# A change to a kernel

A Trainium2 kernel in Tile for eight cores. Each change is traced through the code before it is run; then its result is given, and at the end why.

## The inputs

From the reference program:

~~~python
kernel_name = 'mk_metaformer_d1_conv_nchw128_r4_de9199'
_drawn_inputs = setup_float32
def setup_float32(seed: int=0):
    np.random.seed(seed)
    _w = jnp.asarray
    def _rec_inputs():
        import jax
        import jax.numpy as jnp
        _gk = jax.random.key(0)
        x = -7.109e-05 + 0.9999 * jax.random.normal(jax.random.fold_in(_gk, 1), (8, 32, 64, 64), jnp.float32)
        return x
    x = _rec_inputs()
    def _L0_conv_setup():
        import jax, jax.numpy as jnp
        import numpy as np
        HEADS = 4
        DIM_HEAD = 32
        LN_EPS = 1e-05
        key = jax.random.key(0)
        k1, k2, k3 = jax.random.split(key, 3)
        B, C, T, F = (8, 32, 64, 64)
        hidden = HEADS * DIM_HEAD
        x = jax.random.normal(k1, (B, C, T, F), dtype=jnp.float32)
        w_qkv = jax.random.normal(k2, (hidden * 3, C), dtype=jnp.float32) * (1.0 / np.sqrt(C))
        b_qkv = jnp.zeros((hidden * 3,), dtype=jnp.float32)
        w_out = jax.random.normal(k3, (C, hidden), dtype=jnp.float32) * (1.0 / np.sqrt(hidden))
        b_out = jnp.zeros((C,), dtype=jnp.float32)
        g_ln = jnp.ones((C,), dtype=jnp.float32)
        return {'x': x, 'w_qkv': w_qkv, 'b_qkv': b_qkv, 'w_out': w_out, 'b_out': b_out, 'g_ln': g_ln}
    _L0_conv_all = _L0_conv_setup()
    _L0_conv_in = {k: v for k, v in _L0_conv_all.items() if k in ('w_qkv', 'b_qkv', 'w_out', 'b_out', 'g_ln')}
    del _L0_conv_all
    def _L0_ffn_setup():
        import jax, jax.numpy as jnp
        import numpy as np
        B, N, D, C, E, K = (8, 2048, 32, 32, 8, 2)
        key = jax.random.key(0)
        k0, k1, k2 = jax.random.split(key, 3)
        x = jax.random.normal(k0, (B, N, D), dtype=jnp.float32)
        router_w = jax.random.normal(k1, (D, E), dtype=jnp.float32) * 0.05
        router_b = jnp.zeros((E,), dtype=jnp.float32)
        expert_w = jax.random.normal(k2, (E, D, C), dtype=jnp.float32) * (1.0 / np.sqrt(D))
        expert_b = jnp.zeros((E, C), dtype=jnp.float32)
        return {'x': x, 'router_w': router_w, 'router_b': router_b, 'expert_w': expert_w, 'expert_b': expert_b}
    _L0_ffn_all = _L0_ffn_setup()
    _L0_ffn_in = {k: v for k, v in _L0_ffn_all.items() if k in ('router_w', 'router_b', 'expert_w', 'expert_b')}
    del _L0_ffn_all
    return {'x': x, 'L0_conv_w_qkv': _L0_conv_in['w_qkv'], 'L0_conv_b_qkv': _L0_conv_in['b_qkv'], 'L0_conv_w_out': _L0_conv_in['w_out'], 'L0_conv_b_out': _L0_conv_in['b_out'], 'L0_conv_g_ln': _L0_conv_in['g_ln'], 'L0_ffn_router_w': _L0_ffn_in['router_w'], 'L0_ffn_router_b': _L0_ffn_in['router_b'], 'L0_ffn_expert_w': _L0_ffn_in['expert_w'], 'L0_ffn_expert_b': _L0_ffn_in['expert_b']}
def setup_float32(seed=0):
    import zlib
    import numpy as np
    out = dict(_drawn_inputs(seed))
    spreads = {'L0_conv_b_qkv': (0.0, 2.0),
     'L0_conv_b_out': (0.0, 0.1),
     'L0_conv_g_ln': (1.0, 0.2),
     'L0_ffn_router_b': (0.0, 0.1),
     'L0_ffn_expert_b': (0.0, 0.1)}
    factors = {'L0_conv_w_qkv': 8.0, 'L0_conv_w_out': 8.0}
    for name, (base, spread) in spreads.items():
        noise = np.random.default_rng([zlib.crc32(name.encode()), seed]).standard_normal(out[name].shape)
        drawn = base * np.exp(spread * noise) if base else spread * noise
        out[name] = jnp.asarray(drawn.astype(out[name].dtype))
    for name, factor in factors.items():
        out[name] = (out[name] * factor).astype(out[name].dtype)
    return out
def setup_inputs():
    return {k: jnp.asarray(v).astype(jnp.bfloat16) for k, v in setup_float32(0).items()}
~~~

## The kernel

This version passes the check below.

~~~python
import numpy as np
import ml_dtypes
import concourse.bass as bass
from concourse import mybir
from concourse.libnrt import logical_to_physical_core_id, PhysicalAddress
from concourse.replica_groups import get_dma_mask_from_physical
F32 = mybir.dt.float32
F32R = mybir.dt.float32r
BF = mybir.dt.bfloat16
I32 = mybir.dt.int32
ACT = mybir.ActivationFunctionType
ALU = mybir.AluOpType
AX = mybir.AxisListType
ENG = mybir.EngineType
LN_EXP_SET = 6
NORM2_LIMIT = 160.0
def input_shard_spec():
    return {"x": (("core_a", "core_b", "hbm"), None, None, None)}
def kernel(tc, ins, outs):
    nc = tc.nc
    x_d = ins["x"]
    wqkv, bqkv = ins["L0_conv_w_qkv"], ins["L0_conv_b_qkv"]
    wout, bout, gln = ins["L0_conv_w_out"], ins["L0_conv_b_out"], ins["L0_conv_g_ln"]
    rw, rb = ins["L0_ffn_router_w"], ins["L0_ffn_router_b"]
    ew, eb = ins["L0_ffn_expert_w"], ins["L0_ffn_expert_b"]
    out = outs[0]
    p = np.arange(128)
    eye = np.eye(128)
    bdg = (p[:, None] // 32 == p[None, :] // 32).astype(np.float64)
    cen = eye - bdg / 32.0
    gm = (p[:, None] // 32 == np.arange(4)[None, :]).astype(np.float64)
    z = np.zeros((128, 44))
    for i in range(44):
        if i % 16 >= 12:
            z[:, i] = gm[:, i % 16 - 12]
    last = (p % 32 == 31).astype(np.float64)[:, None]
    sel = np.zeros((128, 4, 128))
    for t in range(4):
        for g in range(4):
            sel[32 * g + 4 * t + p // 32, t, p] = 1.0
    coef = np.ones((128, 2, 33))
    coef[:, 0, 32], coef[:, 1, 32] = 6.0 / 38.4, 0.0
    perm = ((p[:, None] % 32) * 4 + p[:, None] // 32 == p[None, :]).astype(np.float64)
    egm = (p[:, None] // 8 == np.arange(4)[None, :]).astype(np.float64)
    consts = np.concatenate([cen, bdg / 32.0, eye, gm, z, last, coef.reshape(128, 66), egm, perm], axis=1)
    NCB = consts.shape[1]
    cb_d = nc.inline_tensor(consts.astype(ml_dtypes.bfloat16), name="cst_b")
    se_d = nc.inline_tensor(sel.reshape(128, 512).astype(ml_dtypes.bfloat16), name="cst_e")
    with tc.sbuf_pool(name="per", bufs=1) as P, tc.sbuf_pool(name="wk", bufs=3) as W, \
            tc.psum_pool(name="pa", bufs=2) as PA, tc.psum_pool(name="pb", bufs=3) as PB, \
            tc.psum_pool(name="pc", bufs=1) as PC:
        nc.scalar.add_instruction(mybir.InstLoadActFuncSet(
            name=nc.get_next_instruction_name(), act_func_set_id=LN_EXP_SET, ins=[], outs=[]))
        wz = P.tile([128, 512], BF, name="wz")
        nc.vector.memset(wz[:], 0.0)
        xv = x_d[:, :, :, :].rearrange("b c (g t) f -> (b g) c (t f)", g=4)
        x = P.tile([128, 1024], BF, name="x")
        cb = P.tile([128, NCB], BF, name="cb")
        nc.sync.dma_start(out=x[:, 0:512], in_=xv[:, :, 0:512])
        nc.scalar.dma_start(out=cb[:], in_=cb_d[:, :])
        wb3 = P.tile([128, 3, 33], BF, name="wb3")
        nc.sync.dma_start(out=x[:, 512:1024], in_=xv[:, :, 512:1024])
        nc.scalar.dma_start(out=wb3[:, :, 0:32], in_=wqkv[:, :].rearrange("(s p) c -> p s c", s=3))
        nc.sync.dma_start(out=wb3[:, :, 32:33], in_=bqkv[:].rearrange("(s p) -> p s", s=3).unsqueeze(2))
        won = P.tile([32, 128], BF, name="won")
        nc.sync.dma_start(out=won[:], in_=wout[:, :])
        sel = P.tile([128, 4, 128], BF, name="sel")
        nc.sync.dma_start(out=sel[:].rearrange("p a b -> p (a b)"), in_=se_d[:, :])
        cenb, bdgb, ident = (cb[:, 128 * i:128 * i + 128] for i in range(3))
        gmb, zb, lastb = cb[:, 384:388], cb[:, 388:432], cb[:, 432:433]
        coef = cb[:, 433:499].rearrange("p (s c) -> p s c", s=2)
        egmb, permb = cb[0:32, 499:503], cb[:, 503:631]
        bog = P.tile([128, 2], BF, name="bog")
        nc.sync.dma_start(out=bog[:, 0:1], in_=bout[:].unsqueeze(0).unsqueeze(2).to_broadcast([4, 32, 1]))
        nc.sync.dma_start(out=bog[:, 1:2], in_=gln[:].unsqueeze(0).unsqueeze(2).to_broadcast([4, 32, 1]))
        rwr = P.tile([128, 8], BF, name="rwr")
        nc.sync.dma_start(out=rwr[:], in_=rw[:, :].unsqueeze(0).to_broadcast([4, 32, 8]))
        rbt = P.tile([128, 8], BF, name="rbt")
        nc.sync.dma_start(out=rbt[:], in_=rb[:].unsqueeze(0).to_broadcast([128, 8]))
        ebr = P.tile([32, 32], BF, name="ebr")
        nc.sync.dma_start(out=ebr[:], in_=eb[:, :].unsqueeze(0).to_broadcast([4, 8, 32]))
        ewr = P.tile([128, 8, 32], BF, name="ewr")
        for g in range(4):
            nc.gpsimd.dma_start(out=ewr[32 * g:32 * g + 32, :, :], in_=ew[:, :, :].rearrange("e d c -> d e c"))
        eps1 = P.tile([128, 1], F32, name="eps1")
        nc.vector.memset(eps1[:], 1e-6)
        eps2 = P.tile([128, 1], F32, name="eps2")
        nc.vector.memset(eps2[:], 1e-5)
        onec = P.tile([128, 1], BF, name="onec")
        nc.vector.memset(onec[:], 1.0)
        xt = P.tile([128, 32, 32], BF, name="xt")
        nc.gpsimd.memset(xt[:, :, 31:32], 1.0)
        order = tc.manual_schedule(engines={ENG.PE, ENG.Activation, ENG.DVE})
        order.__enter__()
        def warm(wd, n):
            for _ in range(n):
                nc.tensor.matmul(wd, wz[:, 0:128], wz[:, 0:wd.shape[-1]], start=True, stop=True)
        wd = PC.tile([128, 512], F32, name="pt")
        warm(wd[:], 5)
        xl = P.tile([128, 1024], BF, name="xl")
        wT = P.tile([128, 2, 128], BF, name="wT")
        wr = P.tile([128, 2, 4, 32], BF, name="wr")
        halves = [slice(0, 512), slice(512, 1024)]
        parts = [slice(0, 256), slice(256, 512), slice(512, 1024)]
        sq = P.tile([128, 1024], BF, name="sq")
        xcs = [PB.tile([128, 512], F32, name="b") for _ in range(3)]
        vas = [PA.tile([128, 512], F32, name="a") for _ in range(2)]
        lns = [P.tile([128, q.stop - q.start], F32, name="ln1%d" % q.start) for q in parts]
        rss = [P.tile([128, q.stop - q.start], F32, name="rs1%d" % q.start) for q in parts]
        def ln_1(i):
            nc.scalar.activation(lns[i][:], vas[i][:, 0:parts[i].stop - parts[i].start], ACT.Ln, bias=eps1[:, 0:1])
        def exp_1(i):
            nc.scalar.activation(rss[i][:], lns[i][:], ACT.Exp, scale=-0.5)
        def mul_1(i):
            nc.vector.tensor_tensor(xl[:, parts[i]], xcs[i][:, 0:parts[i].stop - parts[i].start], rss[i][:], ALU.mult)
        for i in range(2):
            nc.tensor.matmul(xcs[i][:, 0:256], cenb, x[:, parts[i]], start=True, stop=True)
            nc.scalar.activation(sq[:, parts[i]], xcs[i][:, 0:256], ACT.Square)
        nc.tensor.matmul(xcs[2][:], cenb, x[:, parts[2]], start=True, stop=True)
        for i in range(2):
            nc.tensor.matmul(vas[i][:, 0:256], bdgb, sq[:, parts[i]], start=True, stop=True)
        ln_1(0)
        ln_1(1)
        exp_1(0)
        exp_1(1)
        nc.vector.tensor_copy(wr[:], wb3[:, 0:2, 0:32].unsqueeze(2).to_broadcast([128, 2, 4, 32]))
        tp = PC.tile([128, 288], BF, name="pt")
        wtp = tp[:, 256:288]
        for i in range(2):
            nc.tensor.transpose(tp[:, 128 * i:128 * i + 128], wr[:, i].rearrange("p g c -> p (g c)"), ident)
        xcb = P.tile([128, 512], BF, name="xcb")
        nc.vector.tensor_copy(xcb[:], xcs[2][:])
        nc.vector.tensor_tensor(sq[:, parts[2]], xcb[:], xcb[:], ALU.mult)
        vas.append(PA.tile([128, 512], F32, name="a"))
        nc.tensor.transpose(wtp, won[:], ident[0:32, 0:32])
        nc.tensor.matmul(vas[2][:], bdgb, sq[:, parts[2]], start=True, stop=True)
        ln_1(2)
        exp_1(2)
        mul_1(0)
        nc.vector.tensor_copy(wT[:].rearrange("p a b -> p (a b)"), tp[:, 0:256])
        mul_1(1)
        bqf = P.tile([128, 1], F32, name="bqf")
        nc.vector.tensor_copy(bqf[:], wb3[:, 0, 32:33])
        wqT, wkT = wT[:, 0, :], wT[:, 1, :]
        bocg = P.tile([128, 1], F32, name="bocg")
        boc = bocg[:, 0:1]
        glf = P.tile([128, 1], F32, name="glf")
        wvr = P.tile([128, 4, 32], BF, name="wvr")
        gx = P.tile([128, 4, 33], BF, name="gx")
        nc.gpsimd.tensor_copy(gx[:, :, 32:33], lastb.unsqueeze(1).to_broadcast([128, 4, 1]))
        nc.gpsimd.tensor_tensor(wvr[:, :, 0:31], wb3[:, 2, 0:31].unsqueeze(1).to_broadcast([128, 4, 31]),
                                wb3[:, 2, 31:32].unsqueeze(1).to_broadcast([128, 4, 31]), ALU.subtract)
        nc.gpsimd.tensor_copy(wvr[:, :, 31:32], wb3[:, 2, 32:33].unsqueeze(1).to_broadcast([128, 4, 1]))
        nc.gpsimd.tensor_copy(glf[:], bog[:, 1:2])
        rww = P.tile([128, 288], BF, name="rww")
        nc.gpsimd.tensor_tensor(rww[:, 0:32].rearrange("p (g e) -> p g e", g=4), rwr[:].unsqueeze(1).to_broadcast([128, 4, 8]),
                                gmb.unsqueeze(2).to_broadcast([128, 4, 8]), ALU.mult)
        nc.gpsimd.tensor_copy(rww[:, 32:288].rearrange("p (o e) -> p o e", e=8), ewr[:].rearrange("p e o -> p o e"))
        cgr = P.tile([128, 128], F32R, name="cgr")
        nc.gpsimd.tensor_scalar(cgr[:], cenb, glf[:, 0:1], None, ALU.mult)
        gmn = P.tile([128, 4], BF, name="gmn")
        nc.gpsimd.tensor_scalar(gmn[:], gmb, 1.0 / 32.0, None, ALU.mult)
        dgr = P.tile([128, 128], F32R, name="dgr")
        nc.gpsimd.tensor_scalar(dgr[:], permb, glf[:, 0:1], None, ALU.mult)
        ebd = P.tile([32, 32, 4], BF, name="ebd")
        nc.gpsimd.tensor_tensor(ebd[:], ebr[:].unsqueeze(2).to_broadcast([32, 32, 4]),
                                egmb.unsqueeze(1).to_broadcast([32, 32, 4]), ALU.mult)
        cwx = P.tile([128, 288], BF, name="cwx")
        cwl = P.tile([128, 32], BF, name="cwl")
        cwt = P.tile([128, 288], F32R, name="cwt")
        qe = P.tile([128, 4, 1024], BF, name="qe")
        qn = P.tile([128, 4, 1024], BF, name="qn")
        pts = P.tile([128, 128], BF, name="pts")
        wos = P.tile([128, 1], F32, name="wos")
        woc = P.tile([128, 32], F32, name="woc")
        wom = P.tile([128, 4, 32], BF, name="wom")
        rk = P.tile([128, 1], F32, name="rk")
        mo = P.tile([128, 32], BF, name="mo")
        def grp(g):
            return slice(32 * g, 32 * g + 32)
        def q_exp(h, g2):
            s = halves[h]
            qc = PA.tile([128, 2, 512], F32, name="a")
            for i in range(2):
                g = 2 * g2 + i
                nc.tensor.matmul(qc[:, i, :], wqT[grp(g), :], xl[grp(g), s], start=True, stop=True)
            nc.scalar.activation(qe[:, 2 * g2:2 * g2 + 2, s], qc[:], ACT.Exp, bias=bqf[:, 0:1])
        def q_sums(h):
            sp = (PC.tile([128, 128], F32, name="pt") if h else PB.tile([128, 128], F32, name="b"))
            for t in range(4):
                for g in range(4):
                    nc.tensor.matmul(sp[grp(g), :], zb[:, 12 - 4 * t:44 - 4 * t],
                                     qe[:, g, 512 * h + 128 * t:512 * h + 128 * t + 128], start=t == 0, stop=t == 3)
            return sp
        def q_ln(sp):
            lq = W.tile([128, 128], F32, name="lq")
            nc.scalar.activation(lq[:], sp[:], ACT.Ln)
            return lq
        def q_recip(lq):
            rq = W.tile([128, 128], BF, name="rq")
            nc.scalar.activation(rq[:], lq[:], ACT.Exp, scale=-1.0)
            return rq
        def q_spread(g2, rq):
            rp = PA.tile([128, 2, 512], F32, name="a")
            for t in range(4):
                for i in range(2):
                    g = 2 * g2 + i
                    nc.tensor.matmul(rp[:, i, 128 * t:128 * t + 128], sel[grp(g), t, :], rq[grp(g), :], start=True, stop=True)
            return rp
        def q_spread1(g2, rq):
            rp = [PB.tile([128, 512], F32, name="b") for _ in range(2)]
            for t in range(4):
                for i in range(2):
                    g = 2 * g2 + i
                    nc.tensor.matmul(rp[i][:, 128 * t:128 * t + 128], sel[grp(g), t, :], rq[grp(g), :], start=True, stop=True)
            return rp
        def q_norm1(h, g, rp):
            nc.vector.tensor_tensor(qn[:, g, halves[h]], rp[:], qe[:, g, halves[h]], ALU.mult)
        def q_norm(h, g, rp):
            nc.vector.tensor_tensor(qn[:, g, halves[h]], rp[:, g % 2, :], qe[:, g, halves[h]], ALU.mult)
        def k_exp(hh, g2):
            kp = PA.tile([128, 2, 4, 128], F32, name="a")
            for t in range(4):
                b = 128 * (4 * hh + t)
                for i in range(2):
                    g = 2 * g2 + i
                    nc.tensor.matmul(kp[:, i, t, :], xl[grp(g), b:b + 128], wkT[grp(g), :], start=True, stop=True)
            ke = W.tile([128, 2, 4, 128], BF, name="ke")
            nc.scalar.activation(ke[:], kp[:], ACT.Exp)
            return ke
        def k_sums(pt, hh, g2, ke):
            for t in range(4):
                for i in range(2):
                    j = (2 * t + i) % 4
                    first = hh == 0 and g2 == 0 and t < 2
                    end = hh == 1 and g2 == 1 and t >= 2
                    nc.tensor.matmul(pt[grp(j), 0:128], xt[:, 16 * hh + 4 * t + 2 * g2 + i, :], ke[:, i, t, :], start=first, stop=end)
        wsq = P.tile([128, 2, 33], BF, name="wsq")
        wsf = P.tile([128, 2, 33], F32, name="wsf")
        wn2 = P.tile([128, 2], F32, name="wn2")
        bad = P.tile([128, 2], BF, name="bad")
        flag = P.tile([1, 1], I32, name="flag")
        def bound():
            nc.vector.tensor_tensor(wsq[:], wb3[:, 0:2, :], coef, ALU.mult)
            nc.vector.tensor_tensor(wsf[:], wsq[:], wb3[:, 0:2, :], ALU.mult)
            nc.vector.reduce_sum(wn2[:], wsf[:], AX.X)
            nc.vector.tensor_scalar(bad[:], wn2[:], NORM2_LIMIT, None, ALU.is_ge)
        def bound_pe():
            bdp = PB.tile([1, 1], F32, name="b")
            nc.tensor.matmul(bdp[:], onec[:], bad[:, 0:1], start=True, stop=False)
            nc.tensor.matmul(bdp[:], onec[:], bad[:, 1:2], start=False, stop=True)
            nc.vector.tensor_scalar(flag[:], bdp[:], 0.0, None, ALU.is_gt)
        def shifted_attention():
            wbd = P.tile([128, 2, 4, 128], BF, name="wbd")
            for i in range(2):
                nc.vector.tensor_tensor(wbd[:, i], wT[:, i].unsqueeze(1).to_broadcast([128, 4, 128]),
                                        gmb.unsqueeze(2).to_broadcast([128, 4, 128]), ALU.mult)
            wqb, wkb = (wbd[:, i].rearrange("p g m -> p (g m)") for i in range(2))
            ones = P.tile([128, 128], BF, name="ones")
            nc.vector.memset(ones[:], 1.0)
            mk8 = P.tile([128, 8], F32, name="mk8")
            for g in range(4):
                for h in range(2):
                    kc = PB.tile([128, 512], F32, name="b")
                    nc.tensor.matmul(kc[:], wbd[:, 1, g, :], xl[:, halves[h]], start=True, stop=True)
                    nc.vector.reduce_max(mk8[:, 2 * g + h:2 * g + h + 1], kc[:], AX.X)
            mk = P.tile([128, 1], BF, name="mk")
            nc.vector.reduce_max(mk[:], mk8[:], AX.X)
            mkp = PB.tile([1, 128], F32, name="b")
            nc.tensor.matmul(mkp[:], mk[:], ident, start=True, stop=True)
            nmk = P.tile([128, 128], BF, name="nmk")
            nc.vector.memset(nmk[:], 0.0)
            nc.vector.tensor_scalar(nmk[0:1, :], mkp[:], -1.0, None, ALU.mult)
            bqp = PB.tile([1, 128], BF, name="b")
            nc.tensor.transpose(bqp[:], wb3[:, 0, 32:33], ident)
            bqr = P.tile([128, 128], BF, name="bqr")
            nc.vector.memset(bqr[:], 0.0)
            nc.vector.tensor_copy(bqr[0:1, :], bqp[:])
            mq = P.tile([128, 8, 16], BF, name="mq")
            nmq = P.tile([128, 1024], BF, name="nmq")
            nc.vector.memset(nmq[:], 0.0)
            for t in range(8):
                qp = PB.tile([128, 512], F32, name="b")
                nc.tensor.matmul(qp[:], ones[:], bqr[:].unsqueeze(1).to_broadcast([128, 4, 128]), start=True, stop=False)
                nc.tensor.matmul(qp[:], xl[:, 128 * t:128 * t + 128], wqb, start=False, stop=True)
                nc.vector.reduce_max(mq[:, t, :], qp[:].rearrange("p (a d) -> p a d", d=32), AX.X)
            for h in range(2):
                mqp = PB.tile([16, 512], BF, name="b")
                for t in range(4):
                    nc.tensor.transpose(mqp[:, 128 * t:128 * t + 128], mq[:, 4 * h + t, :], ident)
                nc.vector.tensor_scalar(nmq[0:16, halves[h]], mqp[:], -1.0, None, ALU.mult)
            for h in range(2):
                for g in range(4):
                    qc = PB.tile([128, 512], F32, name="b")
                    nc.tensor.matmul(qc[:], sel[:, g, :], nmq[:, halves[h]], start=True, stop=False)
                    nc.tensor.matmul(qc[:], wbd[:, 0, g, :], xl[:, halves[h]], start=False, stop=True)
                    nc.scalar.activation(qe[:, g, halves[h]], qc[:], ACT.Exp, bias=bqf[:, 0:1])
            sp = PB.tile([128, 512], F32, name="b")
            for g in range(4):
                nc.tensor.matmul(sp[grp(g), :], zb[:, 12:44], qe[:, g, halves[0]], start=True, stop=True)
            rf = P.tile([128, 512], F32, name="rf")
            nc.vector.tensor_scalar(rf[:], sp[:], 0.5, None, ALU.max)
            nc.scalar.activation(rf[:], rf[:], ACT.Ln)
            rq = P.tile([128, 512], BF, name="rq5")
            nc.scalar.activation(rq[:], rf[:], ACT.Exp, scale=-1.0)
            for g in range(4):
                rp = PB.tile([128, 512], F32, name="b")
                nc.tensor.matmul(rp[:], sel[grp(g), 0, :], rq[grp(g), :], start=True, stop=True)
                nc.vector.tensor_tensor(qn[:, g, halves[0]], rp[:], qe[:, g, halves[0]], ALU.mult)
            pp = PC.tile([128, 512], F32, name="pt")
            for t in range(8):
                kp = PB.tile([128, 512], F32, name="b")
                nc.tensor.matmul(kp[:], ones[:], nmk[:].unsqueeze(1).to_broadcast([128, 4, 128]), start=True, stop=False)
                nc.tensor.matmul(kp[:], xl[:, 128 * t:128 * t + 128], wkb, start=False, stop=True)
                ke = W.tile([128, 512], BF, name="kes")
                nc.scalar.activation(ke[:], kp[:], ACT.Exp)
                nc.tensor.matmul(pp[:], xt[:, 4 * t:4 * t + 4, :].rearrange("p g c -> p (g c)"), ke[:], start=t == 0, stop=t == 7)
            for j in range(4):
                nc.vector.tensor_copy(pts[grp(j), :], pp[grp(j), 128 * j:128 * j + 128])
        def m_chain():
            mp = PB.tile([128, 33], F32, name="b")
            for h in range(4):
                nc.tensor.matmul(mp[grp(h), :], pts[:, grp(h)], gx[:, h, :], start=True, stop=True)
            nc.vector.reciprocal(rk[:], mp[:, 32:33])
            nc.vector.tensor_scalar(mo[:], mp[:, 0:32], rk[:, 0:1], None, ALU.mult)
        def forms():
            gxp = PB.tile([128, 128], F32, name="b")
            nc.tensor.matmul(gxp[:], wvr[:].rearrange("p j c -> p (j c)"), wom[:].rearrange("p h c -> p (h c)"), start=True, stop=True)
            nc.vector.tensor_copy(gx[:, :, 0:32], gxp[:].rearrange("p (h c) -> p h c", h=4))
            cwp = PB.tile([128, 288], F32, name="b")
            nc.tensor.matmul(cwp[:], cenb, rww[:], start=True, stop=True)
            nc.vector.tensor_copy(cwx[:], cwp[:])
            nc.vector.tensor_tensor(cwl[:], cwp[:, 0:32], cwx[:, 0:32], ALU.subtract)
            nc.vector.tensor_scalar(cwt[:], cwp[:], glf[:, 0:1], None, ALU.mult)
            bp = PB.tile([128, 1], F32, name="b")
            nc.tensor.matmul(bp[:], cenb, bog[:, 0:1], start=True, stop=True)
            nc.vector.tensor_copy(bocg[:, 0:1], bp[:])
        def attention():
            ke00 = k_exp(0, 0)
            forms()
            ke01 = k_exp(0, 1)
            sp = q_sums(0)
            lq = q_ln(sp)
            rq = q_recip(lq)
            pt = PC.tile([128, 512], F32, name="pt")
            ke10 = k_exp(1, 0)
            k_sums(pt, 0, 0, ke00)
            ke11 = k_exp(1, 1)
            ra, rb = q_spread1(0, rq)
            k_sums(pt, 0, 1, ke01)
            q_norm1(0, 0, ra)
            q_exp(1, 0)
            q_norm1(0, 1, rb)
            ra, rb = q_spread1(1, rq)
            k_sums(pt, 1, 0, ke10)
            q_norm1(0, 2, ra)
            q_exp(1, 1)
            k_sums(pt, 1, 1, ke11)
            nc.vector.tensor_copy(pts[:], pt[:, 0:128])
            q_norm1(0, 3, rb)
            m_chain()
        bound()
        q_exp(0, 0)
        nc.vector.reduce_sum(wos[:], wtp, AX.X)
        nc.vector.tensor_scalar(wos[:], wos[:], -1.0 / 32.0, None, ALU.mult)
        nc.vector.tensor_scalar(woc[:], wtp, wos[:, 0:1], 32.0 ** -0.5 / 4096.0, ALU.add, ALU.mult)
        nc.vector.tensor_tensor(wom[:], woc[:].unsqueeze(1).to_broadcast([128, 4, 32]),
                                gmb.unsqueeze(2).to_broadcast([128, 4, 32]), ALU.mult)
        bound_pe()
        mul_1(2)
        q_exp(0, 1)
        xtp = PC.tile([128, 32, 32], BF, name="pt")
        for t in range(4):
            nc.tensor.transpose(xtp[:, 4 * t:4 * t + 4, :].rearrange("p g c -> p (g c)"), xl[:, 128 * t:128 * t + 128], ident)
        nc.vector.tensor_copy(xt[:, 0:16, 0:31], xtp[:, 0:16, 0:31])
        for t in range(4, 8):
            nc.tensor.transpose(xtp[:, 4 * t:4 * t + 4, :].rearrange("p g c -> p (g c)"), xl[:, 128 * t:128 * t + 128], ident)
        need = nc.values_load(flag[0:1, 0:1], engines=(ENG.PE, ENG.Activation, ENG.DVE), min_val=0, max_val=1)
        nc.vector.tensor_copy(xt[:, 16:32, 0:31], xtp[:, 16:32, 0:31])
        with tc.If(need, preferred_fallthrough_block=False) as cmp:
            shifted_attention()
            forms()
            m_chain()
        with cmp.Else():
            attention()
        tmp = P.tile([128, 1024], F32R, name="tmp")
        gT = P.tile([32, 1024], BF, name="gT")
        ys = P.tile([128, 8, 1024], BF, name="ys")
        zt = P.tile([128, 8, 1024], BF, name="zt")
        G = [128, 4, 4, 8]
        class Half:
            def __init__(self, h, eng):
                self.h, self.s, self.eng = h, halves[h], eng
            def proj(self):
                self.op = PB.tile([128, 512], F32, name="b")
                for g in range(4):
                    nc.tensor.matmul(self.op[grp(g), :], mo[:], qn[:, g, self.s], start=True, stop=True)
            def square2(self):
                self.sq2 = W.tile([128, 512], BF, name="sq2")
                nc.scalar.activation(self.sq2[:], self.op[:], ACT.Square, bias=boc)
            def var2(self):
                self.va = PB.tile([128, 512], F32, name="b")
                nc.tensor.matmul(self.va[:], bdgb, self.sq2[:], start=True, stop=True)
            def ln2(self):
                self.ln = W.tile([128, 512], F32, name="ln512")
                nc.scalar.activation(self.ln[:], self.va[:], ACT.Ln, bias=eps2[:, 0:1])
            def exp2(self):
                self.rs = W.tile([128, 512], F32, name="rs512")
                nc.scalar.activation(self.rs[:], self.ln[:], ACT.Exp, scale=-0.5)
            def norm2(self):
                nc.vector.scalar_tensor_tensor(tmp[:, self.s], self.op[:], boc, self.rs[:], ALU.add, ALU.mult)
            def center(self):
                self.tc = PB.tile([128, 512], F32, name="b")
                nc.tensor.matmul(self.tc[:], cenb, x[:, self.s], start=True, stop=False)
            def center_tmp(self):
                nc.tensor.matmul(self.tc[:], cgr[:], tmp[:, self.s], start=False, stop=True)
            def square3(self):
                self.sq3 = W.tile([128, 512], BF, name="sq3")
                nc.scalar.activation(self.sq3[:], self.tc[:], ACT.Square)
            def logits(self):
                self.lv = PC.tile([128, 4, 36], F32, name="pt")
                for t in range(4):
                    c = slice(512 * self.h + 128 * t, 512 * self.h + 128 * t + 128)
                    nc.tensor.matmul(self.lv[:, t, 0:32], x[:, c], cwx[:, 0:32], start=True, stop=False)
                    nc.tensor.matmul(self.lv[:, t, 0:32], x[:, c], cwl[:], start=False, stop=False)
                    nc.tensor.matmul(self.lv[:, t, 0:32], tmp[:, c], cwt[:, 0:32], start=False, stop=True)
            def var3(self):
                for t in range(4):
                    nc.tensor.matmul(self.lv[:, t, 32:36], self.sq3[:, 128 * t:128 * t + 128], gmn[:], start=True, stop=True)
            def dev3(self):
                l3 = W.tile([128, 4, 4], F32, name="l3")
                nc.scalar.activation(l3[:], self.lv[:, :, 32:36], ACT.Ln, bias=eps2[:, 0:1])
                self.r3 = W.tile([128, 4, 4], F32, name="r3")
                nc.scalar.activation(self.r3[:], l3[:], ACT.Exp, scale=-0.5)
            def experts(self, u):
                y = [PA.tile([128, 2, 2, 256], F32, name="a") for _ in range(2)]
                for k in range(2):
                    for g in range(4):
                        b = 512 * self.h + 128 * (2 * u + k)
                        nc.tensor.matmul(y[g // 2][:, g % 2, k, :], x[grp(g), b:b + 128], cwx[grp(g), 32:288], start=True, stop=False)
                    for g in range(4):
                        b = 512 * self.h + 128 * (2 * u + k)
                        nc.tensor.matmul(y[g // 2][:, g % 2, k, :], tmp[grp(g), b:b + 128], cwt[grp(g), 32:288], start=False, stop=True)
                return y
            def copy(self, u, g2, y):
                k = 4 * self.h + 2 * u
                nc.scalar.copy(ys[:, k:k + 2].rearrange("p t (g c) -> p g t c", g=4)[:, 2 * g2:2 * g2 + 2], y[:])
            def scores(self):
                lr = W.tile(G, F32, name="lr")
                nc.vector.tensor_tensor(lr[:], self.lv[:, :, 0:32].rearrange("p t (g e) -> p t g e", e=8),
                                        self.r3[:].unsqueeze(3).to_broadcast(G), ALU.mult)
                self.lg = W.tile(G, F32, name="lg")
                nc.vector.tensor_tensor(self.lg[:], lr[:], rbt[:].unsqueeze(1).unsqueeze(2).to_broadcast(G), ALU.add)
            def tops(self):
                self.mx = W.tile([128, 4, 4, 8], F32, name="mx")
                for t in range(4):
                    for g in range(4):
                        nc.vector.max(self.mx[:, t, g, :], self.lg[:, t, g, :])
            def shifted(self):
                m1, m2 = self.mx[:, :, :, 0:1], self.mx[:, :, :, 1:2]
                self.dd = W.tile([128, 4, 4, 9], F32, name="dd")
                nc.vector.tensor_tensor(self.dd[:, :, :, 8:9], m2, m1, ALU.subtract)
                nc.vector.tensor_tensor(self.dd[:, :, :, 0:8], self.lg[:], m1.to_broadcast(G), ALU.subtract)
                self.k2 = W.tile(G, F32, name="k2")
                nc.vector.tensor_tensor(self.k2[:], self.lg[:], m2.to_broadcast(G), ALU.is_ge)
            def exps(self):
                self.ex = W.tile([128, 4, 4, 9], F32, name="ex")
                nc.scalar.activation(self.ex[:], self.dd[:], ACT.Exp)
            def gates(self):
                dn = W.tile([128, 4, 4], F32, name="dn")
                nc.vector.tensor_scalar(dn[:], self.ex[:, :, :, 8], 1.0, None, ALU.add)
                em = W.tile(G, F32, name="em")
                self.eng.tensor_tensor(em[:], self.ex[:, :, :, 0:8], self.k2[:], ALU.mult)
                nc.vector.reciprocal(dn[:], dn[:])
                dr = W.tile([128, 4, 4], F32, name="dr")
                nc.vector.tensor_tensor(dr[:], dn[:], self.r3[:], ALU.mult)
                self.gr = W.tile(G, BF, name="gr")
                nc.vector.tensor_tensor(self.gr[:], em[:], dr[:].unsqueeze(3).to_broadcast(G), ALU.mult)
                self.gt = W.tile(G, BF, name="gt")
                self.eng.tensor_tensor(self.gt[:], em[:], dn[:].unsqueeze(3).to_broadcast(G), ALU.mult)
            def times(self, t, eng):
                k = 4 * self.h + t
                eng.tensor_tensor(zt[:, k, :].rearrange("p (o g e) -> p g o e", g=4, e=8),
                                  ys[:, k, :].rearrange("p (g o e) -> p g o e", g=4, e=8),
                                  self.gr[:, t].unsqueeze(2).to_broadcast([128, 4, 32, 8]), ALU.mult)
            def turn_pe(self):
                self.gtp = PC.tile([32, 512], BF, name="pt")
                for t in range(4):
                    nc.tensor.transpose(self.gtp[:, 128 * t:128 * t + 128], self.gt[:, t].rearrange("p g e -> p (g e)"), ident)
            def turn_copy(self):
                nc.scalar.copy(gT[:, self.s], self.gtp[:])
        class Chunk:
            def __init__(self, s):
                self.s, self.w = s, s.stop - s.start
            def residual(self):
                self.fp = PB.tile([128, self.w], F32, name="b")
                nc.tensor.matmul(self.fp[:], permb, x[:, self.s], start=True, stop=False)
                nc.tensor.matmul(self.fp[:], dgr[:], tmp[:, self.s], start=False, stop=False)
            def bias(self, last=False):
                nc.tensor.matmul(self.fp[:], ebd[:].rearrange("p c g -> p (c g)"), gT[:, self.s], start=False, stop=last)
            def add(self, i, last=False):
                k = self.s.start // 128 + i
                for e in range(8):
                    nc.tensor.matmul(self.fp[:, 128 * i:128 * i + 128], zt[:, k, :].rearrange("p (m e) -> p m e", e=8)[:, :, e],
                                     ident, start=False, stop=last and e == 7)
            def finish(self):
                f = own[:, self.s]
                nc.scalar.copy(f, self.fp[:])
                return f
        chunks = [slice(256 * i, 256 * i + 256) for i in range(4)]
        own = P.tile([128, 1024], BF, name="own")
        recv = [P.tile([128, 8, c.stop - c.start], BF, name="recv%d" % c.start) for c in chunks]
        A, B = Half(0, nc.gpsimd), Half(1, nc.vector)
        C = [Chunk(c) for c in chunks]
        wd = PB.tile([128, 256], F32, name="b")
        def idle(n):
            warm(wd[:], n)
        A.proj()
        A.square2()
        sp = q_sums(1)
        idle(3)
        lq = q_ln(sp)
        rq = q_recip(lq)
        A.var2()
        A.ln2()
        A.exp2()
        r0 = q_spread(0, rq)
        A.center()
        r1 = q_spread(1, rq)
        q_norm(1, 0, r0)
        idle(5)
        A.norm2()
        A.center_tmp()
        A.square3()
        A.logits()
        q_norm(1, 1, r0)
        q_norm(1, 2, r1)
        q_norm(1, 3, r1)
        idle(2)
        A.var3()
        A.dev3()
        idle(2)
        B.proj()
        A.scores()
        B.square2()
        y0 = A.experts(0)
        A.tops()
        idle(2)
        B.var2()
        B.ln2()
        A.copy(0, 0, y0[0])
        B.center()
        A.shifted()
        idle(9)
        A.exps()
        B.exp2()
        A.copy(0, 1, y0[1])
        A.gates()
        B.norm2()
        B.center_tmp()
        B.square3()
        B.logits()
        B.var3()
        B.dev3()
        y1 = A.experts(1)
        A.times(0, nc.vector)
        A.times(1, nc.vector)
        A.copy(1, 0, y1[0])
        A.copy(1, 1, y1[1])
        A.turn_pe()
        A.times(2, nc.gpsimd)
        C[0].residual()
        C[0].add(0)
        B.scores()
        B.tops()
        y0 = B.experts(0)
        C[0].add(1)
        B.shifted()
        B.exps()
        B.copy(0, 0, y0[0])
        A.turn_copy()
        B.copy(0, 1, y0[1])
        A.times(3, nc.vector)
        C[0].bias(True)
        fin = [C[0].finish()]
        y1 = B.experts(1)
        C[1].residual()
        C[1].bias()
        C[1].add(1)
        B.gates()
        B.times(0, nc.vector)
        C[1].add(0, True)
        B.copy(1, 0, y1[0])
        B.times(1, nc.vector)
        B.copy(1, 1, y1[1])
        B.turn_pe()
        fin.append(C[1].finish())
        C[2].residual()
        C[2].add(0)
        B.turn_copy()
        B.times(2, nc.vector)
        C[2].add(1)
        C[2].bias(True)
        B.times(3, nc.vector)
        C[3].residual()
        C[3].bias()
        C[3].add(0)
        fin.append(C[2].finish())
        C[3].add(1, True)
        fin.append(C[3].finish())
        order.__exit__(None, None, None)
        pid = nc.sync.partition_id()
        with tc.collective(replica_groups=[list(range(8))], shared_outs=[r[:] for r in recv], sems=len(chunks)) as cc:
            for arm in tc.SwitchCoreId([ENG.Pool], n=128):
                rank = arm.logical % 8
                base = arm.logical - rank
                me = arm.pa.phys
                if rank:
                    to = logical_to_physical_core_id(base)
                    pa = PhysicalAddress.from_phys(to)
                    for i in range(len(chunks)):
                        cc.remote_dma(recv[i][:, rank, :], fin[i], remote_sem=cc.sems[i], pid=pa.pnc,
                                      routing_id=pa.rid, dma_engine_mask=get_dma_mask_from_physical(me, to))
                else:
                    n = sum(bin(get_dma_mask_from_physical(logical_to_physical_core_id(base + r), me)).count("1")
                            for r in range(1, 8))
                    cc.wait_entry_barrier(synchronizes=[r[:] for r in recv])
                    for i in range(len(chunks)):
                        cc.wait_inc(cc.sems[i], n, acquire=[recv[i][:]])
        ov = out[:, :, :, :].rearrange("b c t f -> b (c t f)").rearrange("b (p j) -> p b j", p=128)
        with tc.If(pid == 0):
            for i, s in enumerate(chunks):
                nc.sync.dma_start(out=ov[:, 1:8, s], in_=recv[i][:, 1:8, :])
                if i % 2:
                    s2 = slice(chunks[i - 1].start, s.stop)
                    nc.sync.dma_start(out=ov[:, 0, s2], in_=own[:, s2])
~~~

## The check

Each version is built for the chip and then run in the instruction-level simulator with its race detector on. The run must end, and the outputs must be finite and agree with the reference within bounds. A version can fail by a data race, a semaphore race, a deadlock, NaN or inf, wrong values, a read of memory that it has not written, or a refusal by the build. The simulator fills memory that was never written with NaN and refuses most reads of bytes that still belong to an earlier tile. Tile gives a tile its slot at its first write; tiles of one tag take their slots in the order in which the code first writes them, while other ready work may be reordered; a deadlock over slots is found when the kernel is built. The race detector takes semaphore waits and drains, with what follows from them, as order. Queue order serves between TensorE's matmuls and transposes, except in the row-tile case below; on another engine it does not order a compute instruction's write after an earlier compute instruction's read, whatever the distance. It also counts as data races, when nothing orders them, two engines on one PSUM bank and 32-partition quadrant, reads included; two matmuls from different row tiles of one tiling mode into one bank and quadrant; and two Pool instructions in which different Q7 cores both read or both write the same 16 partitions, the cores being counted from each operand's start partition. A wait on an engine's compute instruction covers its earlier compute instructions. Most reads of SBUF or PSUM bytes last written under another tensor's name are refused, padding included.

## Change 1, to the kernel above

~~~diff
--- before.py
+++ after.py
@@ -95,8 +95,8 @@
         def warm(wd, n):
             for _ in range(n):
                 nc.tensor.matmul(wd, wz[:, 0:128], wz[:, 0:wd.shape[-1]], start=True, stop=True)
-        wd = PC.tile([128, 512], F32, name="pt")
-        warm(wd[:], 5)
+        wd0 = PC.tile([128, 512], F32, name="pt")
+        warm(wd0[:], 5)
         xl = P.tile([128, 1024], BF, name="xl")
         wT = P.tile([128, 2, 128], BF, name="wT")
         wr = P.tile([128, 2, 4, 32], BF, name="wr")
@@ -335,54 +335,59 @@
             bp = PB.tile([128, 1], F32, name="b")
             nc.tensor.matmul(bp[:], cenb, bog[:, 0:1], start=True, stop=True)
             nc.vector.tensor_copy(bocg[:, 0:1], bp[:])
-        def attention():
-            ke00 = k_exp(0, 0)
-            forms()
+        def attention(ke00):
             ke01 = k_exp(0, 1)
             sp = q_sums(0)
             lq = q_ln(sp)
             rq = q_recip(lq)
+            forms()
             pt = PC.tile([128, 512], F32, name="pt")
+            k_sums(pt, 0, 0, ke00)
             ke10 = k_exp(1, 0)
-            k_sums(pt, 0, 0, ke00)
+            ra, rb = q_spread1(0, rq)
             ke11 = k_exp(1, 1)
-            ra, rb = q_spread1(0, rq)
             k_sums(pt, 0, 1, ke01)
             q_norm1(0, 0, ra)
             q_exp(1, 0)
             q_norm1(0, 1, rb)
-            ra, rb = q_spread1(1, rq)
             k_sums(pt, 1, 0, ke10)
-            q_norm1(0, 2, ra)
             q_exp(1, 1)
             k_sums(pt, 1, 1, ke11)
+            ra, rb = q_spread1(1, rq)
             nc.vector.tensor_copy(pts[:], pt[:, 0:128])
+            q_norm1(0, 2, ra)
             q_norm1(0, 3, rb)
             m_chain()
+        wd = PB.tile([128, 256], F32, name="b")
+        def idle(n):
+            warm(wd[:], n)
         bound()
+        idle(5)
         q_exp(0, 0)
+        idle(6)
+        mul_1(2)
+        q_exp(0, 1)
+        bound_pe()
         nc.vector.reduce_sum(wos[:], wtp, AX.X)
         nc.vector.tensor_scalar(wos[:], wos[:], -1.0 / 32.0, None, ALU.mult)
         nc.vector.tensor_scalar(woc[:], wtp, wos[:, 0:1], 32.0 ** -0.5 / 4096.0, ALU.add, ALU.mult)
         nc.vector.tensor_tensor(wom[:], woc[:].unsqueeze(1).to_broadcast([128, 4, 32]),
                                 gmb.unsqueeze(2).to_broadcast([128, 4, 32]), ALU.mult)
-        bound_pe()
-        mul_1(2)
-        q_exp(0, 1)
         xtp = PC.tile([128, 32, 32], BF, name="pt")
         for t in range(4):
             nc.tensor.transpose(xtp[:, 4 * t:4 * t + 4, :].rearrange("p g c -> p (g c)"), xl[:, 128 * t:128 * t + 128], ident)
         nc.vector.tensor_copy(xt[:, 0:16, 0:31], xtp[:, 0:16, 0:31])
         for t in range(4, 8):
             nc.tensor.transpose(xtp[:, 4 * t:4 * t + 4, :].rearrange("p g c -> p (g c)"), xl[:, 128 * t:128 * t + 128], ident)
+        nc.vector.tensor_copy(xt[:, 16:32, 0:31], xtp[:, 16:32, 0:31])
         need = nc.values_load(flag[0:1, 0:1], engines=(ENG.PE, ENG.Activation, ENG.DVE), min_val=0, max_val=1)
-        nc.vector.tensor_copy(xt[:, 16:32, 0:31], xtp[:, 16:32, 0:31])
+        ke00 = k_exp(0, 0)
         with tc.If(need, preferred_fallthrough_block=False) as cmp:
             shifted_attention()
             forms()
             m_chain()
         with cmp.Else():
-            attention()
+            attention(ke00)
         tmp = P.tile([128, 1024], F32R, name="tmp")
         gT = P.tile([32, 1024], BF, name="gT")
         ys = P.tile([128, 8, 1024], BF, name="ys")
@@ -512,13 +517,10 @@
         recv = [P.tile([128, 8, c.stop - c.start], BF, name="recv%d" % c.start) for c in chunks]
         A, B = Half(0, nc.gpsimd), Half(1, nc.vector)
         C = [Chunk(c) for c in chunks]
-        wd = PB.tile([128, 256], F32, name="b")
-        def idle(n):
-            warm(wd[:], n)
         A.proj()
         A.square2()
         sp = q_sums(1)
-        idle(3)
+        idle(5)
         lq = q_ln(sp)
         rq = q_recip(lq)
         A.var2()
@@ -528,7 +530,7 @@
         A.center()
         r1 = q_spread(1, rq)
         q_norm(1, 0, r0)
-        idle(5)
+        idle(10)
         A.norm2()
         A.center_tmp()
         A.square3()
@@ -539,7 +541,7 @@
         idle(2)
         A.var3()
         A.dev3()
-        idle(2)
+        idle(3)
         B.proj()
         A.scores()
         B.square2()
@@ -557,12 +559,14 @@
         A.copy(0, 1, y0[1])
         A.gates()
         B.norm2()
+        y1 = A.experts(1)
+        idle(3)
         B.center_tmp()
         B.square3()
         B.logits()
+        idle(2)
         B.var3()
         B.dev3()
-        y1 = A.experts(1)
         A.times(0, nc.vector)
         A.times(1, nc.vector)
         A.copy(1, 0, y1[0])
@@ -571,15 +575,15 @@
         A.times(2, nc.gpsimd)
         C[0].residual()
         C[0].add(0)
+        C[0].add(1)
         B.scores()
         B.tops()
         y0 = B.experts(0)
-        C[0].add(1)
         B.shifted()
         B.exps()
         B.copy(0, 0, y0[0])
+        B.copy(0, 1, y0[1])
         A.turn_copy()
-        B.copy(0, 1, y0[1])
         A.times(3, nc.vector)
         C[0].bias(True)
         fin = [C[0].finish()]
~~~

### Trace

1. The hunks in the diff's order.
 - `wd` becomes `wd0` (PC, tag "pt"), name only.
 - `attention` takes `ke00`. `forms()` moves after `q_recip`. `k_sums`, `q_spread1` and the `pts` copy are reordered (tags "b", "ke", "a", "pt").
 - The idle tile `wd` (PB, tag "b", bufs 3) is created before `bound()`. `idle(5)` and `idle(6)` are added there.
 - `bound_pe` and the `wos`/`woc`/`wom` chain move after `q_exp(0, 1)`.
 - The second `xt` copy moves before `values_load`, and `k_exp(0, 0)` before the `If`.
 - Idle counts change after the branch. `A.experts(1)` moves before `B.center_tmp`, and `idle(3)`/`idle(2)` are added.
 - `C[0].add(1)` moves up. `B.copy(0, 1)` moves before `A.turn_copy`.

2. `wd0`: `warm(wd0[:], 5)` passes the tile as an argument, and the new closure `idle` reads the later `wd`. No name is read before its assignment.

3. First write of `wd`, at `idle(5)`. The three "b" slots hold `xcs[0..2]`, so is a slot free? `mul_1(0)` is the last reader of `xcs[0]` and `mul_1(1)` of `xcs[1]`. Both stand in the DVE order before `bound()` and need only `exp_1(0)` and `exp_1(1)`, which precede on ACT. None waits on idle, so `wd` takes the slot of `xcs[0]`. `xcs[2]` stays until `mul_1(2)`, whose inputs need no idle product. `bdp` takes the slot of `xcs[1]`. No cycle.

4. `wd` now lives through the branch, leaving two "b" slots. Can `attention` run on two? In order: `sp` is freed by `q_ln`; `gxp` by the `gx` copy; `cwp` by the third DVE read (`cwt`); `bp` by the `bocg` copy. Each release precedes the demand two tiles later. `ra, rb` take both slots and are freed by `q_norm1(0, 0, ra)` and `q_norm1(0, 1, rb)`, both written before the second `q_spread1(1, rq)`. `mp` needs the slot that `q_norm1(0, 2, ra)` frees, and DVE does that before `reciprocal`. The PE wait at `mp` depends on DVE work whose PE inputs (`k_sums` ending, `q_spread1`) are already queued earlier. Closed.

5. The shifted branch on two slots: `kc`, `mkp`, `bqp`, `qp`, `mqp`, `qc`, `sp`, `rp` and `kp` are each read before the tile after next is written, so one or two live at once suffices. The following `forms` and `m_chain` are counted in step 4.

6. Tag "ke", three slots and four tiles. Order of first writes: `ke00` before the `If`, then `ke01`, `ke10`, `ke11`. `ke11` needs a slot back; the only reader of `ke00`, `k_sums(pt, 0, 0, ke00)`, stands before `ke10`. If the slot of `ke00` were returned only after the branch, would `ke11` hang? It would then wait for `ke01`, read by `k_sums(pt, 0, 1, ke01)`, which on PE follows only the `k_exp(1, 1)` matmuls. Those need the PA slot of the (0,1) tile, freed by the exponential of `ke01`, earlier on ACT. PE can go on while ACT waits, so no cycle arises either way. In the shifted branch `ke00` is merely unread.

7. Values in `ke00`: `k_exp(0, 0)` reads `xl[:, 0:512]` from `mul_1(0)` and `mul_1(1)`, and `wkT` from the `wT` copy, all earlier. The drawn `w_qkv` rows have squared norm near 64 with spread about 16, so 160 is not likely reached and Else runs. The exponentials stay in fp32 and bf16 range.

8. `pt` accumulation after the reorder. For (0,0): t=0 writes quadrants j=0,1 and t=1 writes j=2,3 with start; t=2,3 add. The calls (0,1), (1,0) and (1,1) follow in the same order as before, and the last has stop at t=2,3. The Trainium skill's PSUM page states that a first matmul clears the whole bank for the quadrants written; here each quadrant gets exactly one, before any add. The other writes in between go to other banks. `pt` waits for `xtp`, whose two `xt` copies precede. Order closed.

9. Moved `wtp` reads: `wos` and `woc` read the `tp` tile under tag "pt", bufs 1. `xtp` is created after them, so its first transpose waits for `woc`. `wom` is read in `forms`, later. `flag` is written in `bound_pe` before `values_load`. DVE order is `mul_1(2)`, `flag`, `wos`; none needs a PE instruction queued behind `xtp`.

10. PA after the branch. `A.experts(1)` needs both `y0` tiles back, through `A.copy(0, 0)` and `A.copy(0, 1)`. On ACT `A.copy(0, 1)` follows `A.exps` and `B.exp2`, which need `A.shifted` and `B.var2`, all ahead of `experts(1)` on PE. `B.square3` comes after that copy, so PE blocking `B.center_tmp` behind `experts(1)` makes no loop. `A.experts(1)` reads `x`, `cwx`, `cwt` and the first half of `tmp` (columns 256 to 511), written by `A.norm2`. Closed.

11. PB in this region: `wd` now lives until the idle before `B.var3`. Beside it `A.op` and `A.va`, then `A.tc` after `A.ln2`; then `B.op`, `B.va`, and `B.tc` after `B.ln2`. Two slots suffice throughout. `C[0].fp` comes after the last idle and also after `B.norm2` frees `B.op`.

12. PC: `B.lv` is read by `B.dev3` and `B.scores`; `A.turn_pe` waits on it. On DVE `A.times(0)`, `A.times(1)` and `B.scores` need nothing behind `turn_pe` on PE. `C[0].add(1)` now sits before `B.experts(0)` and reads `zt[:, 1]` from `A.times(1)`, ahead on DVE. The `fp` bits were set by `residual`, so the sum is unchanged, and `bias(True)` still closes. `A.turn_copy` after `B.copy(0, 1)` needs only `gtp`; `B.experts(0)` feeding that copy is not behind `bias`. No loop.

13. Row tiles: each `kp`, `qc`, `rp` and `y` bank takes one row group per tile. Reuse by another row group goes through the ACT or DVE reader's release. The idle matmuls use all 128 rows and a bank no other engine reads while `wd` lives. No bank race arises.

14. Forecast: no fault is met. The riskiest new access is `ke00`, written before the `If` and read inside Else while `ke11` wants its slot; by step 6 no cycle arises either way. The long hold of one "b" slot is closed by the counts in steps 4 and 11. What remains is how the builder treats a slot released inside a branch, which the printed lines do not show.

Verdict before the run: it passes the check (chance of passing: 86 in 100).

### Result

The version deadlocked.

~~~text
concourse.bass_interp.DeadlockException: Deadlock detected!
Tile b_306 (needed by I-299, BassTileConditionalBlock from kernel.py::385) is waiting for a slot of tag 'b' (without tag= or offset=, a tile's tag is its name) of pool 'pb' (bufs=3); only 1 of that tag's slots is held (by b_232), but this control-flow block can't start until as many are free as its body uses.
If the tiles on a line above must be live at the same time, raise bufs= for their tag or give some of them another tag.
Core 0, ins I-662, InstMatmult from kernel.py::402 deadlocked waiting for instruction I-606, InstTensorTensor from kernel.py::218 to complete in instruction I-662
Core 0, ins I-662, InstMatmult from kernel.py::402 deadlocked waiting for instruction I-433, InstTensorTensor from kernel.py::309 to complete in instruction I-662
Core 0, ins I-662, InstMatmult from kernel.py::402 deadlocked waiting for instruction I-651, InstTensorScalarPtr from kernel.py::325 to complete in instruction I-662
Core 0, ins I-662, InstMatmult from kernel.py::402 deadlocked waiting for instruction I-513, InstTensorScalarPtr from kernel.py::325 to complete in instruction I-662
Core 0, ins I-662, InstMatmult from kernel.py::402 deadlocked waiting for instruction I-508, InstMatmult from kernel.py::323 to start in instruction I-662
Core 0, ins I-662, InstMatmult from kernel.py::402 deadlocked waiting for instruction I-299, BassTileConditionalBlock from kernel.py::385 to start in instruction I-662
Core 0, ins I-662, InstMatmult from kernel.py::402 deadlocked waiting for instruction I-646, InstMatmult from kernel.py::323 to start in instruction I-662
Core 0, ins I-663, InstMatmult from kernel.py::402 deadlocked waiting for instruction I-436, InstTensorTensor from kernel.py::309 to complete in instruction I-663
Core 0, ins I-663, InstMatmult from kernel.py::402 deadlocked waiting for instruction
~~~

## Trying a fix

The message says the block at kernel.py::385, the `If`, waits for tag 'b' (bufs=3) because b_232 is held and the block starts only when as many slots are free as its body uses. Steps 4 and 5 counted tiles live together, but the start rule reserves the body's use, which with one slot held exceeds the two left. b_232 is likely `wd`: the change writes it at `idle(5)` before the `If` and again afterwards, so its release waits behind the block. `A.proj`'s matmul, line 402, waits for the block. The last line is cut. A repair can let `wd` end before the block; a fresh tile afterwards keeps every idle matmul. The same slip is possible in 'ke': `ke00` is held while the body writes three tiles over three slots, so perhaps it needs storage elsewhere.

~~~diff
--- before.py
+++ after.py
@@ -226,5 +226,5 @@
                     g = 2 * g2 + i
                     nc.tensor.matmul(kp[:, i, t, :], xl[grp(g), b:b + 128], wkT[grp(g), :], start=True, stop=True)
-            ke = W.tile([128, 2, 4, 128], BF, name="ke")
+            ke = (W if hh or g2 else P).tile([128, 2, 4, 128], BF, name="ke")
             nc.scalar.activation(ke[:], kp[:], ACT.Exp)
             return ke
@@ -518,4 +518,5 @@
         A, B = Half(0, nc.gpsimd), Half(1, nc.vector)
         C = [Chunk(c) for c in chunks]
+        wd = PB.tile([128, 256], F32, name="b")
         A.proj()
         A.square2()
~~~

The first `wd` ends at `idle(6)`, so all three 'b' slots can be free at the `If`; `idle` then reads the second `wd`, first written after `A.proj`. `ke00` sits in pool P, leaving three 'ke' slots for the body. That costs 2 KiB per partition, within a total near 160 KiB of about 208, and no PSUM. A second fault in the reordered code after the branch may have been hidden; the recounted slots show none, so the risk is modest. Chance of passing: 88 in 100.

The patched version passed the check.

The run confirms that the 'b' hold at the `If` was the fault; the patched version was not run on a chip. The patch cures it, keeps the reorder and every idle call, and spends 2 KiB per partition on `ke00`. That hunk was not tested alone, so "it needs storage elsewhere" is unproven: step 6's `ke00` reader is inside Else. The second `wd` could also stand directly after the Else.

## Why change 1 failed

The message states the deciding rule, for a tag like "b" here, none of whose held slots belongs to a tile that the body uses: a control-flow block starts only when as many slots of the tag are free as its body uses. Slots that would come back inside the body do not help it start. The original kernel created the idle tile only after the join, so none crossed the block and all three "b" slots could be free at entry.

On a chip. The build stops while the instructions are being ordered, so no program exists and nothing reaches a chip.

The trace in hindsight. Step 4 noticed that `wd` lives through the branch but asked "Can `attention` run on two?", counting slots returned tile by tile inside the body. Step 5 did the same with "one or two live at once suffices". Both assumed that the block takes slots as it goes. The test should have been the slots free at entry, three less one, against a body that writes many more than three "b" tiles and so uses all three slots. Step 6 counted tag "ke" in the same way: it followed slots inside the body and never looked at the slots free at entry.

Step 14 declared the long hold "closed by the counts in steps 4 and 11" while leaving slot handling around a branch open, and spent that doubt on `ke00`, whose last reader is inside the block; no printed line of the message, which is cut, names its tag. Step 11's count of two slots after the branch is compatible with the patched version, where the second `wd` holds one from its first idle.

To carry over. When a change moves a tile's first write ahead of a `tc.If` while its last use stays after the join, and the block uses no tile of that tag written before it, compare the slots of its tag free at entry with the slots that the whole body uses (at most `bufs`, however many tiles it writes), not with what the body needs at any one moment.
